# A change to a kernel

A Trainium2 kernel in raw Bass. Each change is traced through the code before it is run; then its result is given, and at the end why.

## The inputs

From the reference program:

~~~python
kernel_name = 'mk_cond_resid_d4_seqx_r4_10edf6'
~~~

The reference program's inputs, by name, type and shape:

~~~text
x: float32 [32, 64, 512]
itok_Bx257_0_4111: int32 [32, 257]
itok_B_37_3939: int32 [32]
itok_B_0_7: int32 [32]
itok_B_0_3: int32 [32]
itok_B_0_6: int32 [32]
L0_cond_Wq: float32 [512, 512]
L0_cond_Wk: float32 [256, 512]
L0_cond_Wv: float32 [256, 512]
L0_cond_Wo: float32 [512, 512]
L0_cond_q_norm_scale: float32 [64]
L0_cond_k_norm_scale: float32 [64]
L0_cond_k_blocks: float32 [4112, 4, 16, 64]
L0_cond_v_blocks: float32 [4112, 4, 16, 64]
L1_cond_weights: float32 [8, 64, 64]
L2_cond_W_base: float32 [512, 512]
L2_cond_Wt: float32 [512, 512]
L2_cond_A: float32 [4, 16, 512]
L2_cond_B_w: float32 [4, 512, 16]
L2_cond_Wp: float32 [512, 512]
L2_cond_scaling: float32 [4]
L3_cond_W: float32 [512, 512]
L3_cond_A: float32 [8, 16, 512]
L3_cond_Bm: float32 [8, 512, 16]
L3_cond_scalings: float32 [8]
~~~

## The kernel

This version passes the check below. Parts that the changes do not touch are left out, as marked.

~~~python
import concourse.bass as bass
from concourse import mybir
from contextlib import ExitStack
import numpy as np
NB, NT, D = 32, 64, 512
G, HD = 4, 64
BLOCK, WINDOW, NSLOT = 16, 256, 257
NPOOL = 16 * NSLOT
TILES = NB // 2
C = D // 128
WS = 21
NW = 5
WK = WS * BLOCK
CH = 3
KP = WK // CH
PAIRS = 2 * KP // BLOCK
SINGLES = KP // BLOCK
PAIR_W = 8 * (PAIRS - 1) + KP
# ... lines 19 to 24 stand in the diff
           [("order", NW * NW * NB), ("off", 1),
            ("pair_times", 1), ("pair_plus", 1), ("even", 1), ("odd", 1), ("pair", PAIR_W), ("single", SINGLE_W), ("ones", NB)],
           [("ident", 128), ("diff", WK), ("hot3", NE3), ("same_u", 128)]]
# ... lines 28 to 32 left out
def constants():
# ... lines 34 to 61 left out
    put("pair", x == 8 * (PAIRS - 1) + off // 2)
    put("single", np.arange(SINGLE_W)[None, :] == 16 * (SINGLES - 1) + off)
# ... lines 64 to 79 stand in the diff
        eng.wait_ge(sem, value)
def build(nc, xt, xtok, kvrows, wkv, wq, wo, qs, ks, w1, wb, wt, a2t, b2t, wpt, s2, w3, a3t, b3t, s3,
          table, kvl, picks, const, constf, constl, out):
    f32, i32, f16, f32r = mybir.dt.float32, mybir.dt.int32, mybir.dt.float16, mybir.dt.float32r
    ALU, ACT, AX = mybir.AluOpType, mybir.ActivationFunctionType, mybir.AxisListType.X
    ctx = ExitStack()
    with ctx:
        def sb(name, shape, dt=f32):
            return ctx.enter_context(nc.sbuf_tensor(name, shape, dt))
        def sem(name):
            return ctx.enter_context(nc.semaphore(name))
# ... lines 91 to 93 left out
        def con(name, rows=128):
            k, c, w = CONST[name]
            return cst[k][0:rows, c:c + w]
# ... lines 97 to 100 left out
        up2_tab = nc.dram_tensor("up2_tab", [NE3 * NE2 * RANK, 512], f32).ap()
        up3_tab = nc.dram_tensor("up3_tab", [NE3 * RANK, 512], f32).ap()
        wide = sb("wide", [128, 2, C, 512])
        wt_s, wpt_s = wide[:, 0], wide[:, 1]
        flat = wide[:].rearrange("p a c n -> p (a c n)")
# ... lines 106 to 112 stand in the diff
        single_rows = windows[0:BLOCK, (NW + 3) * WS * NB:(NW + 3) * WS * NB + 2 * SINGLES * NB].rearrange(
            "p (s k b) -> p s k b", k=2, b=NB)
        scl2, scl3 = sb("scl2", [128, 1]), sb("scl3", [128, 1])
        picks_s = sb("picks_s", [1, 3 * NB], i32)
        kvb = sb("kvb", [128, NB], i32)
# ... lines 118 to 128 left out
        first_slot = sb("first_slot", [NB, 1], i32)
        blk_i = sb("blk_i", [NB, WS], i32)
        blk = sb("blk", [NB, WS])
        cover = sb("cover", [NB, NW * BLOCK], f16)
# ... lines 133 to 139 stand in the diff
            nr[w] = dict(sq=[sb(f"{w}_sq{i}", [128, h, 64]) for i in range(2 if w == "k" else 1)], ss=sb(w + "_ss", [128, h]), ms=sb(w + "_ms", [128, h]),
# ... lines 141 to 154 left out
        def early(name, shape, dt=f32):
            return early_ctx.enter_context(nc.sbuf_tensor(name, shape, dt))
# ... lines 157 to 164 left out
        def setup(name, shape, dt=f32):
            return setup_ctx.enter_context(nc.sbuf_tensor(name, shape, dt))
# ... lines 167 to 188 left out
        cross_s = early("cross_s", [128, NE3, 64])
# ... lines 190 to 207 stand in the diff
        tb = [ctx.enter_context(nc.psum_tensor(f"tb{i}", [128, 512], f32)) for i in range(2)]
        ob = [ctx.enter_context(nc.psum_tensor(f"ob{i}", [128, 512], f32)) for i in range(2)]
        names = """l_const l_few l_late l_table l_kvc l_kv l_scale l_wt l_wpt l_wb l_w3 l_ab3 l_w1 l_scl l_picks
            set_dve blk_ready zeroed tab_ready sin_done slot_ready scale_ready qtab_ready
            blkd_ready blkrow_mm blkrow_ev covered same_ready rows0_ready rows1_ready later_ready lose_mm wcode_ready win_mm rows_ready
# ... lines 213 to 219 stand in the diff
        S = {n: sem(n) for n in names}
        l_wkv = [sem(f"l_wkv{i}") for i in range(C)]
# ... lines 222 to 229 stand in the diff
            waits = [(sem, v if isinstance(v, int) else eng.snap(eng.to_reg(v)))
                     for sem, v in waits if not isinstance(v, int) or v > 0]
            if waits:
                eng.wait_ge(S["l_const"], 16)
                for sem, v in waits:
                    eng.wait_ge(sem, v)
        splits = [(w[0][:, c], w[1][:, c], src[:, c]) for w, src in ((wq_s, wq), (wo_s, wo)) for c in range(C)]
        HALF_A = TILES // 2
        def angle_table(eng, w, n):
            a, b = n // 2, n % 2
            tab, wave = ((costab, cosx), (costab, cosx), (sintab, nsinx), (sintab, sinx))[n]
# ... lines 241 to 243 left out
        def _(sp):
# ... lines 245 to 253 left out
            for w, src in (("q", qs), ("k", ks)):
                sp.dma_start(nscale[w][:], src.partition_broadcast(128)).then_inc(S["l_scale"], 16)
# ... lines 256 to 263 left out
            for n in range(TILES):
# ... lines 265 to 284 left out
                for dst, src, name in pieces[max(n - 1, 0):n] + late_pieces[2 * max(n - HALF_A, 0):2 * max(n - HALF_A + 1, 0)]:
                    sp.dma_start(dst, src).then_inc(S[name], 16)
# ... lines 287 to 293 left out
            sp.dma_start(up3_tab, b3_s[:]).then_inc(S["tabs_stored"], 16)
            def store_up_tables():
                for e in range(NE3 // 2):
                    sp.wait_ge(S["up_ev"], e + 1)
                    sp.dma_start(up2_tab[128 * e:128 * e + 128], up_s[e][:]).then_inc(S["up_stored"], 16)
                sp.wait_ge(S["up_stored"], 16 * NE3 // 2)
            def load_xq(n, before):
                after(sp, S["xq_lo"], before)
                sp.dma_start(xt_s[0][:], xt[n]).then_inc(S["l_xq"], 16)
            def load_picked(t, layer=True, up=True):
                i = t.c % 2
                for u in range(2):
                    n = t.n(2, u)
                    s, e2, e3 = (sp.value_load(picks_s[0:1, n + NB * k:n + NB * k + 1] if isinstance(n, int)
                                               else picks_s[0:1, bass.ds(n + NB * k, 1)], min_val=0, max_val=most)
                                 for k, most in enumerate((7, NE2 - 1, NE3 - 1)))
                    if layer:
                        sp.dma_start(w1i[i][64 * u:64 * u + 64, 64 * u:64 * u + 64], w1_tab[s]).then_inc(l_pick["w1"][i], 16)
# ... lines 312 to 319 stand in the diff
            def tile(t, first, stores, more):
                if first:
# ... lines 322 to 327 left out
                wait_alone(sp, (S["s_mm"], t.b(1, 4, 2)))
# ... lines 329 to 332 left out
                if first:
                    store_up_tables()
                if stores:
# ... lines 336 to 350 stand in the diff
        @block.gpsimd
        def _(pool):
# ... lines 353 to 356 left out
            def root(w, h, value):
                pool.wait_ge(S[w + "_ms"], value)
# ... lines 359 to 367 left out
            P.tensor_tensor(blkd[:], blk[:].unsqueeze(2).to_broadcast([NB, WS, NB]),
                            con("ident", NB)[:, 0:NB].unsqueeze(1).to_broadcast([NB, WS, NB]), ALU.mult).then_inc(S["blkd_ready"], 1)
# ... lines 370 to 390 left out
            for n in range(4):
# ... lines 392 to 394 left out
                if n == 2:
                    pool.wait_ge(S["rows_ready"], 1)
                    fresh = fresh_rows.rearrange("p (s b) -> p s b", b=NB)
                    for k, parity in ((1, "even"), (2, "odd")):
                        P.tensor_scalar(pair_rows[:, :, k, :], fresh[:, 0:PAIRS, :], con(parity, BLOCK), None, ALU.mult)
                    P.tensor_copy(single_rows[:, :, 1, :], fresh[:, PAIRS:WS, :]).then_inc(S["rows1_ready"], 1)
                root("k", 4, n + 4)
            pool.wait_ge(S["l_w1"], 16)
# ... lines 403 to 409 stand in the diff
            kvpairs = kvrows.rearrange("(n a) f -> n (a f)", a=2)
            def gather_pair(t, u, k):
                r, done = t.ring(u + k, 2)
                nc.gpsimd.indirect_dma_start(
                    kv_s[r][:, 0:2, :].rearrange("p a f -> p (a f)"), None, kvpairs,
                    bass.IndirectOffsetOnAxis(ap=idx_b[r][:, 0:1], axis=0),
                    bounds_check=NPOOL * BLOCK // 2 - 1, oob_is_err=False).then_inc(kv_old[r], 16)
            def gather_single(t, u, k):
                r, done = t.ring(u + k, 2)
                nc.gpsimd.indirect_dma_start(
                    kv_s[r][:, 2, :], None, kvrows, bass.IndirectOffsetOnAxis(ap=idx_b[r][:, CH:CH + 1], axis=0),
                    bounds_check=NPOOL * BLOCK - 1, oob_is_err=False).then_inc(kv_old[r], 16)
            def gather_new(t, u, k):
                r, done = t.ring(u + k, CH)
                for c in range(CH):
                    nc.gpsimd.indirect_dma_start(
                        kv_s[r][:, c, :], None, newkv, bass.IndirectOffsetOnAxis(ap=idx_b[r][:, (1, 2, 4)[c]:(1, 2, 4)[c] + 1], axis=0),
                        bounds_check=NB * NT - 1, oob_is_err=False).then_inc(kv_new[r], 16)
            t0 = Tile(0, 0)
# ... lines 429 to 451 stand in the diff
            def lay_over(t, u, k):
# ... lines 453 to 491 stand in the diff
            act.dma_start(cst[0][:], const).then_inc(S["l_const"], 16)
# ... lines 493 to 498 left out
            def key_copy(n):
# ... lines 500 to 502 left out
                nc.scalar.activation(kvo[i][:], gb[n % 2][:], ACT.Copy).then_inc(S["k_copied"], 1)
# ... lines 504 to 514 left out
            def square(n, bank):
                act.wait_ge(S["q_mm"], n)
                nc.scalar.activation(nr["q"]["sq"][0][:], bank[:].rearrange("p (h d) -> p h d", h=8),
                                     ACT.Square).then_inc(S["q_sq"], 1)
            def queries(n, used, bank):
                act.wait_ge(S["qt_mm"], n)
                after(act, S["s_mm"], used)
                nc.scalar.activation(qt_s[:], bank[:], ACT.Copy).then_inc(S["qt_ready"], 1)
# ... lines 523 to 561 left out
            def keys(t, u, k, parts=range(2)):
                for p in parts:
                    act.wait_ge(S["kt_mm"], t.b(u, 2, 2 * k + p + 1))
                    after(act, S["s_mm"], t.b(u, 4, 4 * (k - 1) + 2 * p + 2))
                    nc.scalar.activation(kt_s[p][:], tb[p][:, 0:WK], ACT.Copy).then_inc(S["kt_ev"], 1)
            def exps(t, u, k, g):
                i = (t.part(u) + k) % 2
                act.wait_ge(S["negs_ready"], t.b(u, 4, 4 * k + g + 1))
                after(act, S["pt_mm"], t.b(u, 4, 4 * (k - 2) + g + 1))
                nc.scalar.activation(prob[i][:, g, :], neg_s[:, g, :], ACT.Exp, bias=negmax[:, g:g + 1], scale=-1.0,
                                     accum_out=psum_p[i][:, g:g + 1]).then_inc(S["exp_done"], 1)
            def probs_t(t, u, g):
                act.wait_ge(S["pt_mm"], t.b(u, 4, g + 1))
                after(act, S["pv_mm"], t.b(u, 2, g // 2 - 1))
                nc.scalar.activation(pt_s[g][:], tb[g % 2][0:KP, 0:CH * 128].rearrange("p (c q) -> p c q", c=CH),
                                     ACT.Copy).then_inc(S["pt_ev"], 1)
            def attn_out(t, u):
                act.wait_ge(S["pv_mm"], t.b(u, 2, 2))
                after(act, S["wo_mm"], t.n(1, 0))
                nc.scalar.activation(ot_s[0][:, :, 64 * u:64 * u + 64],
                                     ob[u][:, 0:256].rearrange("p (k t) -> p k t", k=4), ACT.Copy).then_inc(S["ot_hi"], 1)
            def copy_bank(src, dst, ready, value, done):
                act.wait_ge(S[ready], value)
                nc.scalar.activation(dst, src, ACT.Copy).then_inc(S[done], 1)
            def layer1(t):
                copy_bank(gb[1][:].rearrange("p (c t) -> p c t", c=C), x2t[:], "l1_mm", t.n(1, 0), "x2_ready")
            def layer1_high(t):
                copy_bank(x2t[:], x2s[0][:], "x2_ready", t.n(1, 0), "x2_hi")
            def layer3(t):
                act.wait_ge(S["out_mm"], t.n(1, 0))
                act.wait_ge(S["stored"], t.n(16, 0))
                nc.scalar.activation(xo[:], gb[0][:], ACT.Copy).then_inc(S["xo_ready"], 1)
            def tile(t, first, last, more):
# ... lines 595 to 638 stand in the diff
            exps(Tile(0, 0), 0, 0, 1)
            evac(down3_s[:].rearrange("p e c r -> p c e r"),
                 gb[0][:].rearrange("p (c e r) -> p c e r", c=C, e=NE3), "down3_mm", "down3_ev")
            exps(Tile(0, 0), 0, 0, 2)
            exps(Tile(0, 0), 0, 0, 3)
# ... lines 644 to 656 stand in the diff
        @block.vector
        def _(dve):
# ... lines 659 to 675 left out
            V.scalar_tensor_tensor(code[:], wt_tok[:], con("code", NB), cover[:], ALU.add, ALU.mult).then_inc(S["covered"], 1)
# ... lines 677 to 697 left out
            V.tensor_scalar(turns[:], turns[:], -1.0, float(np.pi / 2), ALU.mult, ALU.add).then_inc(S["tab_ready"], 1)
# ... lines 699 to 702 left out
            dve.wait_ge(S["sin_done"], 1)
# ... lines 704 to 710 stand in the diff
                dve.wait_ge(done("sq"), value)
                V.reduce_sum(k["ss"][:], k["sq"][sq][:], AX).then_inc(done("ss"), 1)
                dve.wait_ge(done("ss"), value)
                V.tensor_scalar(k["ms"][:], k["ss"][:], 1.0 / HD, 1e-6, ALU.mult, ALU.add).then_inc(done("ms"), 1)
# ... lines 715 to 720 stand in the diff
                                ALU.mult).then_inc(done("t2"), 1)
                if midway:
                    midway()
                dve.wait_ge(done("t2"), value)
# ... lines 725 to 729 left out
                dve.wait_ge(done("rstd"), value)
                dve.wait_ge(done("n"), value)
                V.tensor_tensor(dst, k["t1"][:], k["rstd"][:].unsqueeze(2).to_broadcast([128, h, 64]),
                                ALU.mult).then_inc(done("rot"), 1)
# ... lines 734 to 739 left out
                V.tensor_tensor(lo, stage[i % STAGES][:], hi.bitcast(f32), ALU.subtract).then_inc(S["split_lo"], 1)
# ... lines 741 to 749 stand in the diff
            for j in range(NW - 2):
# ... lines 751 to 755 left out
            V.tensor_tensor(later[:], same[:, :, (WS - NW) * NB:], con("order", NB).rearrange("p (j e) -> p j e", j=NW),
                            ALU.mult).then_inc(S["later_ready"], 1)
# ... lines 758 to 760 left out
            V.scalar_tensor_tensor(wcode[:], tb[0][0:NB, 0:NW * BLOCK], 0.0, code[:], ALU.is_equal, ALU.mult).then_inc(S["wcode_ready"], 1)
# ... lines 762 to 771 left out
            for n in range(5, 12):
                key_tile(n)
# ... lines 774 to 780 stand in the diff
                    split_low(n - 5)
            link(V.tensor_scalar(start[:], k0f[:], -16.0, con("wpos"), ALU.mult, ALU.add))
# ... lines 783 to 786 left out
            def m23_low(c, bank):
                dve.wait_ge(S["m23_hi"], c + 1)
                V.tensor_tensor(m23_s[1][:, c], bank[:], m23_s[0][:, c].bitcast(f32), ALU.subtract).then_inc(S["m23_lo"], 1)
# ... lines 790 to 792 left out
            def make_mask(t, u, k):
# ... lines 794 to 796 left out
                V.scalar_tensor_tensor(m[:], con("diff"), col(band), con("diff"), ALU.subtract, ALU.mult).then_inc(S["mask_band"], 1)
                dve.wait_ge(S["mask_band"], t.b(u, 1, k + 1))
                V.tensor_scalar(m[:], m[:], col(limit), -NEG, ALU.is_gt, ALU.mult).then_inc(S["mask_ready"], 1)
            def scores(t, u, k, heads=range(G)):
                dve.wait_ge(S["mask_ready"], t.b(u, 1, k + 1))
                for g in heads:
                    wait_alone(dve, (S["s_mm"], t.b(u, 4, 4 * k + g + 1)),
                               (S["exp_done"], t.b(u, 4, 4 * (k - 1) + g + 1)))
                    V.tensor_tensor_reduce(out=neg_s[:, g, :], in0=sbk[g % 2][:, 0:WK], in1=mask[(t.part(u) + k) % 2][:],
                                           scale=-1.0 / 16, scalar=3.0e38, op0=ALU.add, op1=ALU.min,
                                           accum_out=negmax[:, g:g + 1]).then_inc(S["negs_ready"], 1)
            def inverse(t, u, k, p):
                i = (t.part(u) + k) % 2
                dve.wait_ge(S["exp_done"], t.b(u, 4, 4 * k + 2 * p + 2))
                V.reciprocal(rinv[i][:, 2 * p:2 * p + 2], psum_p[i][:, 2 * p:2 * p + 2]).then_inc(S["rinv_ready"], 1)
            def norm(t, u, k, heads):
                i = (t.part(u) + k) % 2
                dve.wait_ge(S["rinv_ready"], t.b(u, 2, 2 * k + heads[0] // 2 + 1))
                for g in heads:
                    V.tensor_scalar(prob[i][:, g, :], prob[i][:, g, :], rinv[i][:, g:g + 1], None, ALU.mult).then_inc(S["prob_ready"], 1)
            def attn_residual(t):
                dve.wait_ge(S["wo_mm"], t.n(1, 0))
                dve.wait_ge(S["l_xtok"], t.n(16, 0))
                V.tensor_tensor(x1[:], gb[1][:], xtok_s[:], ALU.add).then_inc(S["x1_ready"], 1)
            def split_x2(t):
                dve.wait_ge(S["x2_hi"], t.n(1, 0))
                V.tensor_tensor(x2s[1][:], x2t[:], x2s[0][:].bitcast(f32), ALU.subtract).then_inc(S["x2_lo"], 1)
            def split_attn(t, u):
                dve.wait_ge(S["ot_hi"], t.b(u, 1, 1))
                V.tensor_tensor(ot_s[1][:, :, 64 * u:64 * u + 64], ob[u][:, 0:256].rearrange("p (k t) -> p k t", k=4),
# ... lines 827 to 866 stand in the diff
                if not last:
                    make_mask(t, 1, 1)
                    make_mask(t, 1, 2)
                    scores(t, 1, 1, (0, 1))
                split_attn(t, 1)
                if not last:
                    scores(t, 1, 1, (2, 3))
                    inverse(t, 1, 1, 0)
            def carry(e):
                dve.wait_ge(S["up2_ev"], 1)
                dve.wait_ge(S["up_mm"], e + 1)
                V.scalar_tensor_tensor(up_s[e][:], (gb[1], ob[1], gb[0], ob[1])[e][:], scl2[:], up2_s[:],
                                       ALU.mult, ALU.add).then_inc(S["up_ev"], 1)
            t0 = Tile(0, 0)
            make_mask(t0, 0, 0)
            make_mask(t0, 0, 1)
# ... lines 883 to 895 stand in the diff
        @block.tensor
        def _(pe):
            mm = nc.tensor.matmul
            def dense(bank, lhs, rhs, more=None):
                for c in range(C):
                    last = mm(bank, lhs(c), rhs(c), start=(c == 0), stop=(c == C - 1 and more is None))
                return last
            def dense3(bank, lhs, rhs, low, more=False, begun=None):
                for c in range(C):
                    for b in range(2):
                        last = mm(bank, lhs(0, c), rhs(b, c), start=(c == 0 and b == 0), stop=False)
                        if begun and c == 0 and b == 0:
                            last.then_inc(begun, 1)
# ... lines 909 to 937 left out
                        lay_index(index_from + c)
# ... lines 939 to 945 stand in the diff
                for k in range(4):
                    last = nc.tensor.transpose(o[:, k // 2, k % 2], qrot[:, 128 * k:128 * k + 128], ident)
                last.then_inc(S["qt_mm"], 1)
# ... lines 949 to 1010 left out
            def carried(e):
# ... lines 1012 to 1032 left out
            def scores(t, u, k, heads):
                if (t.part(u) + k) % 2 == 0 and heads[0] == 0:
                    pe.wait_ge(S["qt_ready"], t.n(1, (u + k) // 2 + 1))
                for g in heads:
                    p, h = g // 2, g % 2
                    if h == 0:
                        pe.wait_ge(S["kt_ev"], t.b(u, 2, 2 * k + p + 1))
                    after(pe, S["negs_ready"], t.b(u, 4, 4 * k + g - 1))
                    v = (u + k) % 2
                    half_rows = slice(64 * h, 64 * h + 64)
                    mm(sbk[h][:, 0:WK], qt_s[half_rows, 256 * p + 128 * v:256 * p + 128 * v + 128], kt_s[p][half_rows, :],
                       start=True, stop=True).then_inc(S["s_mm"], 1)
            def probs_t(t, u, g, last_batch):
                i = t.part(u) % 2
                if g >= 2:
                    pe.wait_ge(S["pt_ev"], t.b(u, 4, g - 1))
                elif last_batch:
                    pe.wait_ge(S["pt_ev"], t.b(u, 4, g - 1))
                else:
                    pe.wait_ge(S["kt_ev"], t.b(u, 2, 2 + g + 1))
                pe.wait_ge(S["prob_ready"], t.b(u, 4, g + 1))
                for c in range(CH):
                    last = nc.tensor.transpose(tb[g % 2][0:KP, 128 * c:128 * c + 128], prob[i][:, g, KP * c:KP * c + KP], ident)
                last.then_inc(S["pt_mm"], 1)
            def values(t, u, p):
# ... lines 1058 to 1060 left out
                for c in range(CH):
                    for h in range(2):
                        g = 2 * p + h
                        last = mm(ob[u][64 * h:64 * h + 64, 128 * p:128 * p + 128], kv_s[r][:, c, 256 + 64 * g:320 + 64 * g],
                                  pt_s[g][:, c, :], start=(c == 0), stop=(c == CH - 1))
                last.then_inc(S["pv_mm"], 1)
            def project(t, more=True):
# ... lines 1068 to 1077 stand in the diff
                picked(t, "w1", 32)
                for c in range(C):
                    last = mm(gb[1][:, 128 * c:128 * c + 128], x1[:, 128 * c:128 * c + 128], w1i[(t.c + 1) % 2][:], start=True, stop=True)
                last.then_inc(S["l1_mm"], 1)
# ... lines 1082 to 1088 stand in the diff
                pe.wait_ge(S["x2_hi"], t.n(1, 0))
                dense3(gb[0][:], lambda p, c: x2s[p][:, c, :], lambda p, c: m23_s[p][:, c, :],
# ... lines 1091 to 1139 stand in the diff
                    pe.wait_ge(S["up_ev"], NE3 // 2)
                values(t, 1, 0)
# ... lines 1142 to 1145 left out
            t0 = Tile(0, 0)
# ... lines 1147 to 1156 left out
            dense(gb[1][:], lambda c: up2t_s[:, c, :, :].rearrange("p a r -> p (a r)"),
                  lambda c: w3_s[:, c, :]).then_inc(S["up2_mm"], 1)
            pe.wait_ge(S["m23_lo"], C)
            dense(ob[1][:, 0:64], lambda c: a3_s[:, c, :], lambda c: up2t_s[:, c, 0, :]).then_inc(S["cross_mm"], 1)
# ... lines 1161 to 1171 stand in the diff
            layer3(end, False)
            layer3_ranks(end)
# ... lines 1174 to 1220 left out
~~~

## The check

Each version is built for the chip and then run in the instruction-level simulator with its race detector on. The run must end, and the outputs must be finite and agree with the reference within bounds. A version can fail by a data race, a semaphore race, a deadlock, NaN or inf, wrong values, a read of memory that it has not written, or a refusal by the build. The simulator fills memory that was never written with NaN and refuses most reads of bytes that still belong to an earlier tile.

## Change 1, to the kernel above

~~~diff
--- before.py
+++ after.py
@@ -19,6 +19,7 @@
 SINGLE_W = 16 * (SINGLES - 1) + KP
 NE2, NE3, RANK = 4, 8, 16
 STAGES = 3
+RING = 8
 NONE = 4096
 NEG = 1.0e30
 _WIDTHS = [[("inv", 32), ("tpos", 1), ("wpos", 1), ("win", 1), ("toff", NW * BLOCK), ("code", 1)],
@@ -64,16 +65,16 @@
     put("ones", np.ones((NB, NB)))
     return t
 class Tile:
-    def __init__(self, j, c):
-        self.j, self.c = j, c
+    def __init__(self, j, c, size=4):
+        self.j, self.c, self.size = j, c, size
     def n(self, per, plus):
-        return self.j * (2 * per) + (per * self.c + plus)
+        return self.j * (self.size * per) + (per * self.c + plus)
     def part(self, u):
         return 2 * self.c + u
     def b(self, u, per, plus):
-        return self.j * (4 * per) + (per * self.part(u) + plus)
+        return self.j * (2 * self.size * per) + (per * self.part(u) + plus)
     def ring(self, u, pieces):
-        q, r = divmod(self.part(u), 4)
+        q, r = divmod(self.part(u), RING)
         return r, self.j * (16 * pieces) + 16 * pieces * (q + 1)
 def after(eng, sem, value):
     if not isinstance(value, int) or value > 0:
@@ -106,7 +107,6 @@
         prob = [flat[:, G * WK * i:G * WK * (i + 1)].rearrange("p (g k) -> p g k", g=G) for i in range(2)]
         neg_s = flat[:, 2 * G * WK:3 * G * WK].rearrange("p (g k) -> p g k", g=G)
         windows = sb("windows", [128, 4 * CH * 512])
-        kv_s = [windows[0:KP, CH * 512 * i:CH * 512 * (i + 1)].rearrange("p (c n) -> p c n", c=CH) for i in range(4)]
         same = windows[0:NB, 0:NW * WS * NB // 2].bitcast(f16).rearrange("p (j n) -> p j n", j=NW)
         fresh_rows = windows[0:BLOCK, NW * WS * NB:(NW + 1) * WS * NB]
         pair_rows = windows[0:BLOCK, (NW + 1) * WS * NB:(NW + 3) * WS * NB].rearrange("p (s k b) -> p s k b", k=CH, b=NB)
@@ -133,7 +133,7 @@
         code = sb("code", [NB, NW * BLOCK])
         wcode = sb("wcode", [NB, NW * BLOCK], f16)
         idx_all = sb("idx_all", [KP, NB, 2 + CH], i32)
-        idx_b = [sb(f"idx_b{i}", [KP, 2 + CH], i32) for i in range(4)]
+        idx_b = [sb(f"idx_b{i}", [KP, 2 + CH], i32) for i in range(RING)]
         xt_s = [sb("xt_s0", [128, C, 128])]
         nr = {}
         for w, h in (("q", 8), ("k", 4)):
@@ -190,18 +190,21 @@
         a2_s = early("a2_s", [128, C, 64])
         b2_s = early("b2_s", [128, C, 64])
         early_ctx.close()
+        windows_more = sb("windows_more", [128, 4 * CH * 512])
+        kv_s = [w[0:KP, CH * 512 * i:CH * 512 * (i + 1)].rearrange("p (c n) -> p c n", c=CH)
+                for w in (windows, windows_more) for i in range(4)]
         up_s = [sb(f"up_s{i}", [128, 512]) for i in range(NE3 // 2)]
+        kt_s = [sb(f"kt_s{p}", [128, WK]) for p in range(2)]
+        mask = [sb(f"mask{i}", [128, WK]) for i in range(2)]
         xtok_s = sb("xtok_s", [128, 512])
         down_sel = [sb(f"down_sel{i}", [128, C, 64]) for i in range(2)]
-        up_sel = [sb(f"up_sel{i}", [64, 512]) for i in range(2)]
-        kt_s = [sb(f"kt_s{p}", [128, WK]) for p in range(2)]
-        mask = [sb(f"mask{i}", [128, WK]) for i in range(2)]
         pt_s = [sb(f"pt_s{i}", [KP, CH, 128]) for i in range(G)]
+        up_sel = [sb(f"up_sel{i}", [128, 512]) for i in range(2)]
         ot_s = [sb(f"ot_{w}", [128, 4, 128], f32r) for w in ("hi", "lo")]
         x1 = sb("x1", [128, 512])
         x2t = sb("x2t", [128, C, 128])
         x2s = [sb(f"x2_{w}", [128, C, 128], f32r) for w in ("hi", "lo")]
-        zm = sb("zm", [64, 128])
+        zm = sb("zm", [128, 128])
         xo = sb("xo", [128, 512])
         gb = [ctx.enter_context(nc.psum_tensor(f"gb{i}", [128, 512], f32)) for i in range(2)]
         sbk = [ctx.enter_context(nc.psum_tensor(f"sbk{i}", [128, 512], f32)) for i in range(2)]
@@ -213,7 +216,7 @@
             idx_mm idx_ready down2_mm down2_ev down3_mm down3_ev up2t_mm up2t_ev up2_mm up2_ev cross_mm cross_ev cross_ready
             wb_ident w3_ident w1_ident m23_mm m23_hi m23_lo b3_scaled up_mm up_ev up_stored tabs_stored split_hi split_lo
             ka_mm k_sq k_copied k_ss k_ms k_rstd k_t2 k_n k_rot
-            q_begun q_mm q_sq q_ss q_ms q_rstd q_n q_t2 q_rot qt_mm qt_ready l_xq xq_hi xq_lo
+            wo_begun q_mm q_sq q_ss q_ms q_rstd q_n q_t2 q_rot qt_mm qt_ready l_xq xq_hi xq_lo
             kt_mm kt_ev s_mm mask_band mask_ready negs_ready exp_done rinv_ready prob_ready
             pt_mm pt_ev pv_mm ot_hi ot_lo idx_copied
             wo_mm x1_ready l_xtok l1_mm x2_hi x2_lo x2_ready z_mm z_ready out_mm xo_ready stored""".split()
@@ -222,8 +225,8 @@
         l_stage = [sem(f"l_stage{i}") for i in range(STAGES)]
         l_xt = [sem(f"l_xt{i}") for i in range(4)]
         kv_stored = [sem(f"kv_stored{i}") for i in range(4)]
-        kv_old = [sem(f"kv_old{i}") for i in range(4)]
-        kv_new = [sem(f"kv_new{i}") for i in range(4)]
+        kv_old = [sem(f"kv_old{i}") for i in range(RING)]
+        kv_new = [sem(f"kv_new{i}") for i in range(RING)]
         l_pick = {w: [sem(f"l_pick_{w}{i}") for i in range(2)] for w in ("w1", "down", "up")}
         block = ctx.enter_context(nc.Block())
         def wait_alone(eng, *waits):
@@ -312,8 +315,9 @@
                         sp.dma_start(down_sel[i][:, :, 32 * u:32 * u + 16], down2_tab[e2]).then_inc(l_pick["down"][i], 16)
                         sp.dma_start(down_sel[i][:, :, 32 * u + 16:32 * u + 32], down3_tab[e3]).then_inc(l_pick["down"][i], 16)
                     if up:
-                        sp.dma_start(up_sel[i][32 * u:32 * u + 16], up2_tab[bass.ds(e3 * 64 + e2 * 16, 16)]).then_inc(l_pick["up"][i], 16)
-                        sp.dma_start(up_sel[i][32 * u + 16:32 * u + 32], up3_tab[bass.ds(e3 * 16, 16)]).then_inc(l_pick["up"][i], 16)
+                        for p in (32 * u, 64 + 32 * u):
+                            sp.dma_start(up_sel[i][p:p + 16], up2_tab[bass.ds(e3 * 64 + e2 * 16, 16)]).then_inc(l_pick["up"][i], 16)
+                            sp.dma_start(up_sel[i][p + 16:p + 32], up3_tab[bass.ds(e3 * 16, 16)]).then_inc(l_pick["up"][i], 16)
             def store_out(n, ready):
                 sp.wait_ge(S["xo_ready"], ready)
                 sp.dma_start(out[n], xo[:]).then_inc(S["stored"], 16)
@@ -336,15 +340,15 @@
                     store_out(t.n(1, -2), t.n(1, -1))
                 after(sp, S["out_mm"], t.n(1, -1))
                 load_picked(t, layer=not first)
-            tile(Tile(0, 0), True, False, True)
-            tile(Tile(0, 1), False, False, True)
-            tile(Tile(0, 2), False, True, True)
+            tile(Tile(0, 0, 2), True, False, True)
+            tile(Tile(0, 1, 2), False, False, True)
+            tile(Tile(0, 2, 2), False, True, True)
             with sp.Fori(0, TILES // 2 - 3) as j:
                 for c in (3, 4):
-                    tile(Tile(j, c), False, True, True)
-            tile(Tile(TILES // 2 - 2, 1), False, True, True)
-            tile(Tile(TILES // 2 - 2, 2), False, True, False)
-            tile(Tile(TILES // 2 - 1, 1), False, True, False)
+                    tile(Tile(j, c, 2), False, True, True)
+            tile(Tile(0, TILES - 3, 2), False, True, True)
+            tile(Tile(0, TILES - 2, 2), False, True, False)
+            tile(Tile(0, TILES - 1, 2), False, True, False)
             store_out(TILES - 2, TILES - 1)
             store_out(TILES - 1, TILES)
             sp.wait_ge(S["stored"], 16 * (TILES + 1))
@@ -403,7 +407,7 @@
             P.tensor_tensor(w1_s[:], w1_s[:], con("ident", 64)[:, 0:64].unsqueeze(1).to_broadcast([64, 8, 64]),
                             ALU.add).then_inc(S["w1_ident"], 1)
             def copy_index(t, u, k):
-                i = (t.part(u) + k) % 4
+                i = (t.part(u) + k) % RING
                 n = t.b(u, 1, k)
                 src = idx_all[:, n:n + 1, :] if isinstance(n, int) else idx_all[:, bass.ds(n, 1), :]
                 nc.gpsimd.tensor_copy(idx_b[i][:], src.rearrange("p a k -> p (a k)")).then_inc(S["idx_copied"], 1)
@@ -429,23 +433,25 @@
             for n in range(7, 11):
                 root("k", 4, n + 1)
             pool.wait_ge(S["idx_ready"], 1)
-            for k in range(4):
+            for k in range(6):
                 copy_index(t0, 0, k)
             for n in range(11, TILES):
                 root("k", 4, n + 1)
                 if n == 11:
                     root("q", 8, 1)
                 if n == 12:
-                    pool.wait_ge(S["idx_copied"], 4)
+                    pool.wait_ge(S["idx_copied"], 6)
                     gather_pair(t0, 0, 0)
-                    gather_single(t0, 0, 0)
                 elif n == 13:
-                    gather_pair(t0, 0, 1)
-                elif n == 14:
-                    gather_single(t0, 0, 1)
-                if n == 14:
                     add_identity(wb_s, ("l_wb", 16 * C), "wb_ident")
                     add_identity(w3_s, ("l_w3", 16 * C), "w3_ident")
+                elif n == 14:
+                    gather_single(t0, 0, 0)
+                elif n == 15:
+                    gather_pair(t0, 0, 1)
+            gather_single(t0, 0, 1)
+            gather_pair(t0, 0, 2)
+            gather_single(t0, 0, 2)
             pool.wait_ge(S["l_scl"], 48)
             pool.wait_ge(S["l_ab3"], 32)
             P.tensor_scalar(b3_s[:], b3_s[:], scl3[:], 1.0, ALU.mult, ALU.mult).then_inc(S["b3_scaled"], 1)
@@ -453,39 +459,44 @@
                 r, done = t.ring(u + k, 2)
                 wait_alone(pool, (kv_old[r], done))
                 gather_new(t, u, k)
-            def slot(t, u, b_left):
-                if u == 0 and b_left >= 2:
-                    wait_alone(pool, (S["kt_mm"], t.b(0, 2, 4)))
-                    lay_over(t, 0, 2)
-                    if b_left >= 3:
-                        wait_alone(pool, (S["idx_copied"], t.b(0, 1, 4)), (S["pv_mm"], t.b(0, 2, 0)), (S["q_begun"], t.n(1, 2)))
-                if u == 1 and b_left >= 1:
+            def slots(t, left):
+                if left >= 4:
+                    wait_alone(pool, (S["wo_begun"], t.n(1, 0)), (S["pv_mm"], t.b(0, 2, -4)), (S["idx_copied"], t.b(0, 1, 6)))
+                    lay_over(t, 0, 3)
+                    if left >= 6:
+                        gather_pair(t, 0, 5)
+                    if left >= 7:
+                        copy_index(t, 0, 6)
+                if left >= 2:
                     root("q", 8, t.n(1, 2))
-                if u == 1 and b_left >= 2:
-                    wait_alone(pool, (S["pt_mm"], t.b(1, 4, 2)))
-                    lay_over(t, 1, 2)
-                    if b_left >= 3:
-                        wait_alone(pool, (S["idx_copied"], t.b(1, 1, 4)), (S["pv_mm"], t.b(1, 2, 0)))
-                if b_left >= 3:
-                    gather_pair(t, u, 3)
-                    gather_single(t, u, 3)
-                if b_left >= 4:
-                    copy_index(t, u, 4)
+                if left >= 6:
+                    wait_alone(pool, (S["s_mm"], t.b(1, 4, 4)))
+                    gather_single(t, 0, 5)
+                if left >= 7:
+                    wait_alone(pool, (S["kt_mm"], t.b(0, 2, 6)), (S["pv_mm"], t.b(0, 2, -2)), (S["idx_copied"], t.b(0, 1, 7)))
+                    gather_pair(t, 0, 6)
+                    gather_single(t, 0, 6)
+                if left >= 5:
+                    wait_alone(pool, (S["qt_mm"], t.n(1, 2)))
+                    lay_over(t, 0, 4)
+                if left >= 8:
+                    copy_index(t, 0, 7)
             for i in range(4):
                 pool.wait_ge(kv_stored[i], 16 * TILES // 4)
             for k in range(2):
                 lay_over(t0, 0, k)
-            gather_pair(t0, 0, 2)
-            gather_single(t0, 0, 2)
-            slot(t0, 0, NB - 1)
-            slot(t0, 1, NB - 2)
-            with pool.Fori(0, TILES // 2 - 2) as j:
-                for c in (1, 2):
-                    for u in range(2):
-                        slot(Tile(j, c), u, 4)
-            for c in (1, 2, 3):
-                for u in range(2):
-                    slot(Tile(TILES // 2 - 2, c), u, 2 * (3 - c) + 1 - u)
+            gather_pair(t0, 0, 3)
+            gather_single(t0, 0, 3)
+            lay_over(t0, 0, 2)
+            pool.wait_ge(S["cross_mm"], 1)
+            gather_pair(t0, 0, 4)
+            gather_single(t0, 0, 4)
+            slots(t0, NB)
+            with pool.Fori(0, 3) as j:
+                for c in range(1, 5):
+                    slots(Tile(j, c), 8)
+            for c in range(1, 3):
+                slots(Tile(3, c), 8 - 2 * c)
         @block.scalar
         def _(act):
             act.dma_start(kvb[:], kvl.partition_broadcast(128)).then_inc(S["l_kv"], 16)
@@ -595,44 +606,43 @@
                 if not first:
                     exps(t, 0, 0, 2)
                     exps(t, 0, 0, 3)
+                if not last:
+                    square(t.n(1, 2), gb[0])
                 probs_t(t, 0, 0)
                 probs_t(t, 0, 1)
                 if first:
                     act.wait_ge(S["up2_mm"], 1)
                     act.wait_ge(S["l_scl"], 48)
                     nc.scalar.activation(up2_s[:], gb[1][:], ACT.Copy, scale=scl2[:]).then_inc(S["up2_ev"], 1)
-                if not last:
-                    square(t.n(1, 2), gb[0])
                 exps(t, 0, 1, 0)
-                if not first:
-                    layer1(t)
                 probs_t(t, 0, 2)
                 probs_t(t, 0, 3)
                 exps(t, 0, 1, 1)
                 if not first:
-                    layer1_high(t)
+                    layer1(t)
                 if not last:
                     keys(t, 1, 1)
+                if not first:
+                    layer1_high(t)
                 attn_out(t, 0)
                 exps(t, 0, 1, 2)
-                exps(t, 0, 1, 3)
                 probs_t(t, 1, 0)
                 probs_t(t, 1, 1)
+                exps(t, 0, 1, 3)
+                if not last:
+                    queries(t.n(1, 2), t.b(1, 4, 4), gb[1])
                 if more:
                     xq_high(t.n(1, 3), xt_s[0], t.n(16, 48))
+                if not first:
+                    layer3(t)
                 probs_t(t, 1, 2)
                 probs_t(t, 1, 3)
                 if not last:
-                    queries(t.n(1, 2), t.b(1, 4, 4), gb[1])
-                if not first:
-                    layer3(t)
-                if not last:
                     exps(t, 1, 1, 0)
+                    exps(t, 1, 1, 1)
                 attn_out(t, 1)
                 if not last:
-                    keys(t, 1, 2, (0,))
-                    exps(t, 1, 1, 1)
-                    keys(t, 1, 2, (1,))
+                    keys(t, 1, 2)
             act.sem_inc(S["stored"], 16)
             keys(Tile(0, 0), 0, 0)
             exps(Tile(0, 0), 0, 0, 0)
@@ -644,13 +654,13 @@
             evac(cross[:], ob[1][:, 0:64], "cross_mm", "cross_ev")
             keys(Tile(0, 0), 0, 1)
             tile(Tile(0, 0), True, False, True)
-            with act.Fori(0, TILES // 2 - 2) as j:
-                for c in (1, 2):
+            with act.Fori(0, 3) as j:
+                for c in range(1, 5):
                     tile(Tile(j, c), False, False, True)
-            tile(Tile(TILES // 2 - 2, 1), False, False, True)
-            tile(Tile(TILES // 2 - 2, 2), False, False, False)
-            tile(Tile(TILES // 2 - 1, 1), False, True, False)
-            end = Tile(TILES // 2, 0)
+            tile(Tile(3, 1), False, False, True)
+            tile(Tile(3, 2), False, False, False)
+            tile(Tile(3, 3), False, True, False)
+            end = Tile(4, 0)
             layer1(end)
             layer1_high(end)
             layer3(end)
@@ -704,7 +714,7 @@
             for n in range(4):
                 last = angle_table(V, "k", n)
             link(last)
-            def norm_rotate(w, h, src, dst, tab, value, sq, gate=None, midway=None, between=None):
+            def norm_rotate(w, h, src, dst, tab, value, sq, gate=None, before=None, midway=None, between=None):
                 def done(step):
                     return S[w + "_" + step]
                 k = nr[w]
@@ -715,6 +725,8 @@
                 cos, sin = (x[w][:, tab:tab + 1, :] if isinstance(tab, int) else x[w][:, bass.ds(tab, 1), :] for x in (costab, sintab))
                 if w == "k":
                     dve.wait_ge(S["k_copied"], value)
+                if before:
+                    before()
                 V.tensor_tensor(k["t1"][:], src, cos.to_broadcast([128, h, 64]), ALU.mult)
                 V.tensor_tensor(k["t2"][:, :, 0:32], src[:, :, 32:64], sin[:, :, 0:32].to_broadcast([128, h, 32]), ALU.mult)
                 V.tensor_tensor(k["t2"][:, :, 32:64], src[:, :, 0:32], sin[:, :, 32:64].to_broadcast([128, h, 32]),
@@ -741,9 +753,9 @@
             def split_xq(count, src):
                 dve.wait_ge(S["xq_hi"], count)
                 V.tensor_tensor(xq_s[1][:], src[:], xq_s[0][:].bitcast(f32), ALU.subtract).then_inc(S["xq_lo"], 1)
-            def query_tile(t, plus, midway, between, bank):
+            def query_tile(t, plus, before, midway, between, bank):
                 norm_rotate("q", 8, bank[:].rearrange("p (h d) -> p h d", h=8), qrot[:].rearrange("p (h d) -> p h d", h=8),
-                            t.n(1, plus), t.n(1, plus + 1), 0, midway=midway, between=between,
+                            t.n(1, plus), t.n(1, plus + 1), 0, before=before, midway=midway, between=between,
                             gate=lambda: after(dve, S["qt_mm"], t.n(1, plus)))
             dve.wait_ge(S["blkrow_ev"], 2)
             brow = blkrow[:].rearrange("p s b -> p (s b)")
@@ -774,7 +786,7 @@
                 if n - 5 < len(splits):
                     split_low(n - 5)
             dve.wait_ge(S["qtab_ready"], 1)
-            query_tile(Tile(0, 0), 0, None, None, sbk[0])
+            query_tile(Tile(0, 0), 0, None, None, None, sbk[0])
             for n in range(12, TILES):
                 key_tile(n)
                 if n - 5 < len(splits):
@@ -827,40 +839,40 @@
                                 ot_s[0][:, :, 64 * u:64 * u + 64].bitcast(f32), ALU.subtract).then_inc(S["ot_lo"], 1)
             def own_ranks(t):
                 dve.wait_ge(S["z_mm"], t.n(1, 0))
-                V.tensor_tensor(zm[:], ob[1][0:64, 0:128], con("same_u", 64), ALU.mult).then_inc(S["z_ready"], 1)
+                V.tensor_tensor(zm[:], ob[1][:, 0:128], con("same_u"), ALU.mult).then_inc(S["z_ready"], 1)
             def tile(t, first, last, more):
                 norm(t, 0, 0, (0, 1))
                 if first:
                     dve.wait_ge(S["cross_ev"], 1)
                     V.tensor_tensor(cross_s[:], cross[:].unsqueeze(1).to_broadcast([128, NE3, 64]),
                                     con("hot3").unsqueeze(2).to_broadcast([128, NE3, 64]), ALU.mult).then_inc(S["cross_ready"], 1)
-                else:
-                    attn_residual(t)
                 inverse(t, 0, 0, 1)
                 norm(t, 0, 0, (2, 3))
-                scores(t, 0, 1, (0, 1))
+                if not first:
+                    attn_residual(t)
+                def before():
+                    scores(t, 0, 1, (0, 1))
                 def midway():
                     inverse(t, 0, 1, 0)
                     norm(t, 0, 1, (0, 1))
-                    scores(t, 0, 1, (2, 3))
                 def between():
                     if first:
                         carry(0)
                         carry(1)
-                    else:
-                        split_x2(t)
-                    inverse(t, 0, 1, 1)
-                    norm(t, 0, 1, (2, 3))
                 if last:
+                    before()
                     midway()
-                    between()
                 else:
-                    query_tile(t, 1, midway, between, gb[0])
+                    query_tile(t, 1, before, midway, between, gb[0])
+                scores(t, 0, 1, (2, 3))
                 if first:
                     carry(2)
                     carry(3)
                 else:
+                    split_x2(t)
                     own_ranks(t)
+                inverse(t, 0, 1, 1)
+                norm(t, 0, 1, (2, 3))
                 split_attn(t, 0)
                 if more:
                     split_xq(t.n(1, 3), xt_s[0])
@@ -883,13 +895,13 @@
             scores(t0, 0, 0)
             inverse(t0, 0, 0, 0)
             tile(t0, True, False, True)
-            with dve.Fori(0, TILES // 2 - 2) as j:
-                for c in (1, 2):
+            with dve.Fori(0, 3) as j:
+                for c in range(1, 5):
                     tile(Tile(j, c), False, False, True)
-            tile(Tile(TILES // 2 - 2, 1), False, False, True)
-            tile(Tile(TILES // 2 - 2, 2), False, False, False)
-            tile(Tile(TILES // 2 - 1, 1), False, True, False)
-            end = Tile(TILES // 2, 0)
+            tile(Tile(3, 1), False, False, True)
+            tile(Tile(3, 2), False, False, False)
+            tile(Tile(3, 3), False, True, False)
+            end = Tile(4, 0)
             attn_residual(end)
             split_x2(end)
             own_ranks(end)
@@ -939,7 +951,7 @@
             def queries(count, bank):
                 pe.wait_ge(S["xq_hi"], count)
                 dense3(bank[:], lambda p, c: xq_s[p][:, c, :], lambda p, c: wq_s[p][:, c, :],
-                       (S["xq_lo"], count), begun=S["q_begun"]).then_inc(S["q_mm"], 1)
+                       (S["xq_lo"], count)).then_inc(S["q_mm"], 1)
             def queries_t(n, bank):
                 pe.wait_ge(S["q_rot"], n)
                 o = bank[:].rearrange("p (a v q t) -> p a q v t", a=2, v=2, q=2)
@@ -1068,10 +1080,10 @@
                 pe.wait_ge(S["qt_ready"], t.n(1, 1) if more else TILES)
                 pe.wait_ge(S["ot_hi"], t.b(0, 1, 0))
                 dense3(gb[1][:], lambda p, c: ot_s[p][:, c, :], lambda p, c: wo_s[p][:, c, :],
-                       (S["ot_lo"], t.b(0, 1, 0))).then_inc(S["wo_mm"], 1)
+                       (S["ot_lo"], t.b(0, 1, 0)), begun=S["wo_begun"]).then_inc(S["wo_mm"], 1)
             def picked(t, w, each):
                 count = (each * (t.n(1, -1) // 2 + 1) if isinstance(t.j, int)
-                         else t.j * each + each * ((t.c - 1) // 2 + 1))
+                         else t.j * (t.size // 2 * each) + each * ((t.c - 1) // 2 + 1))
                 pe.wait_ge(l_pick[w][(t.c + 1) % 2], count)
             def layer1(t):
                 pe.wait_ge(S["x1_ready"], t.n(1, 0))
@@ -1082,7 +1094,12 @@
             def ranks(t):
                 pe.wait_ge(S["x2_ready"], t.n(1, 0))
                 picked(t, "down", 64)
-                dense(ob[1][0:64, 0:128], lambda c: down_sel[(t.c + 1) % 2][:, c], lambda c: x2t[:, c, :]).then_inc(S["z_mm"], 1)
+                for c in range(C // 2):
+                    for h in range(2):
+                        k = C // 2 * h + c
+                        last = mm(ob[1][64 * h:64 * h + 64, 0:128], down_sel[(t.c + 1) % 2][:, k], x2t[:, k, :],
+                                  start=(c == 0), stop=(c == C // 2 - 1))
+                last.then_inc(S["z_mm"], 1)
             def layer3(t, queries_in_bank):
                 if queries_in_bank:
                     pe.wait_ge(S["q_t2"], t.n(1, 2))
@@ -1091,49 +1108,48 @@
                        (S["x2_lo"], t.n(1, 0)), more=True)
             def layer3_ranks(t):
                 pe.wait_ge(S["z_ready"], t.n(1, 0))
-                picked(t, "up", 64)
+                picked(t, "up", 128)
                 mm(gb[0][:], zm[:], up_sel[(t.c + 1) % 2][:], start=False, stop=True).then_inc(S["out_mm"], 1)
             def tile(t, first, last):
                 if not first:
                     project(t)
-                probs_t(t, 0, 0, False)
-                probs_t(t, 0, 1, False)
                 if not last:
                     if first:
                         pe.wait_ge(S["down3_ev"], 1)
                     queries(t.n(1, 2), gb[0])
+                probs_t(t, 0, 0, False)
+                probs_t(t, 0, 1, False)
                 scores(t, 0, 1, (0, 1))
+                probs_t(t, 0, 2, False)
+                probs_t(t, 0, 3, False)
+                scores(t, 0, 1, (2, 3))
                 if first:
                     carried(0)
                     carried(1)
                 else:
                     layer1(t)
-                probs_t(t, 0, 2, False)
-                probs_t(t, 0, 3, False)
-                scores(t, 0, 1, (2, 3))
-                if not first:
-                    ranks(t)
                 if not last:
                     keys_t(t, 1, 1)
                 values(t, 0, 0)
                 values(t, 0, 1)
+                if not first:
+                    ranks(t)
                 probs_t(t, 1, 0, last)
                 probs_t(t, 1, 1, last)
-                if first:
-                    carried(2)
-                    carried(3)
-                else:
-                    layer3(t, not last)
-                probs_t(t, 1, 2, last)
-                probs_t(t, 1, 3, last)
                 if not last:
                     if not first:
                         pe.wait_ge(S["x2_ready"], t.n(1, 0))
                     else:
                         pe.wait_ge(S["up_ev"], 1)
                     queries_t(t.n(1, 2), gb[1])
-                if not first:
+                if first:
+                    carried(2)
+                    carried(3)
+                else:
+                    layer3(t, not last)
                     layer3_ranks(t)
+                probs_t(t, 1, 2, last)
+                probs_t(t, 1, 3, last)
                 if not last:
                     scores(t, 1, 1, (0, 1))
                 if first:
@@ -1161,11 +1177,13 @@
             pe.wait_ge(S["split_lo"], len(splits))
             keys_t(t0, 0, 1)
             tile(t0, True, False)
-            with pe.Fori(0, TILES // 2 - 1) as j:
-                for c in (1, 2):
+            with pe.Fori(0, 3) as j:
+                for c in range(1, 5):
                     tile(Tile(j, c), False, False)
-            tile(Tile(TILES // 2 - 1, 1), False, True)
-            end = Tile(TILES // 2, 0)
+            tile(Tile(3, 1), False, False)
+            tile(Tile(3, 2), False, False)
+            tile(Tile(3, 3), False, True)
+            end = Tile(4, 0)
             project(end, False)
             layer1(end)
             ranks(end)
~~~

### Trace

1. The diff hunk by hunk.
 - `RING = 8` replaces a ring of 4.
 - `Tile` gets `size=4`; `n`, `b` and `ring` scale with it.
 - `kv_s` moves to after `early_ctx.close()`, half in `windows` and half in the new `windows_more`.
 - `idx_b`, `kv_old` and `kv_new` grow to 8.
 - `up_sel` and `zm` grow to 128 partitions; some buffers are reordered.
 - `q_begun` is replaced by `wo_begun`.
 - SP: `up_sel` is loaded twice, and tiles get `size` 2.
 - Pool: 6 index copies up front, gathers reordered, `slot` becomes `slots`.
 - ACT, DVE and PE: tile bodies reordered, loops of 3 trips by 4 tiles.
 - DVE: a `before` hook in `norm_rotate`.
 - PE: `ranks` is split in two halves on partitions 0-63 and 64-127 of `ob[1]`, and `layer3_ranks` waits `picked(t, "up", 128)`.

2. Do the tile numbers still cover 0 to 15? TILES = 16. SP: 0, 1, 2, then `Fori(0, 5)` with 2j + c for c in 3, 4, which is 3 to 12, then 13, 14, 15. ACT, DVE and PE: 0, then 4j + c for j < 3 and c in 1..4, which is 1 to 12, then Tile(3,1), (3,2), (3,3) = 13, 14, 15, and `end` = Tile(4,0) = 16. Pool: 0, 1 to 12, then 13 and 14. All engines agree.

3. `ring`: a trip of j advances 8 parts, so each of 8 slots is visited once per trip and its semaphore rises by 16 × pieces. `self.j * (16 * pieces) + 16 * pieces * (q + 1)` gives exactly that; part 14 with j = 0 is slot 6, second visit, 64 for two pieces. Correct.

4. `picked` in the loop: the integer form gives each × ((n−1)//2 + 1). With n = 4j + c this is each × (2j + (c−1)//2 + 1), and the new code has `t.j * (t.size // 2 * each)` = 2j × each. Equal. For "up", one tile now issues 2 (u) × 2 (p) × 2 DMAs × 16 = 128, which is what the wait asks. "down" stays 64. Rows p = 0, 32, 64, 96 of 32 each cover all 128 of `up_sel`.

5. The split in `ranks`: halves write partitions 0-63 and 64-127 of `ob[1]`. The PSUM page of the Trainium skill says that a first matmul clears the bits of its bank on the quadrants it writes, so the second half's start does not clear the first half's sum. `zm` then multiplies by `con("same_u")` over 128 rows. Whether rows 64-127 of that constant hold the mask is in a left-out `put` line; open.

6. `windows_more` is taken after `early_ctx.close()` and so can share bytes with early buffers such as `cross_s`. Gathers into slot 4 come after `pool.wait_ge(S["cross_mm"], 1)`, yet `cross_s` is written later, by DVE in tile 0. Whether slots 4 to 7 share those bytes depends on allocations in left-out lines. The space total cannot be formed either. Both open.

7. Now the Pool stream by batch. Initial copies: `for k in range(6)` gives batches 0 to 5, with `idx_copied` = 6. Gathers before `slots`: 0, 1, 2, 3, 4. `lay_over`: 0, 1, 2. Each `slots(t, left)` of tile n then handles `lay_over` 2n+3 and 2n+4, gathers 2n+5 and 2n+6, copies 2n+6 and 2n+7.
 - Tile 0, left 32: copies 6, 7, so `idx_copied` ends at 8. The first wait asks 6 and the later one 7; both are met.
 - Tile 6 (j = 1, c = 2): the first wait is 8 + 4 + 6 = 18. Copies so far are 6 + 2 × 6 = 18. Met.
 - Tile 12 (j = 2, c = 4), left 8: copies 30 and 31. Total 6 + 13 × 2 = 32, every column of `idx_all`.
 - Tile 13, Tile(3,1), left 6: the first wait is 24 + 2 + 6 = 32, met. Gather 31 and `lay_over` 29, 30 follow. `left >= 7` and `left >= 8` fail, so no copy is made.

8. Tile 14, `slots(Tile(3, 2), 4)`. Does its first wait fit the final count? `if left >= 4:` is true, and `wait_alone(pool, (S["wo_begun"], t.n(1, 0)), (S["pv_mm"], t.b(0, 2, -4)), (S["idx_copied"], t.b(0, 1, 6)))` runs whole; the index wait is not under the inner `if left >= 6:`. `b(0, 1, 6)` = 3 × 8 + (4 + 6) = 34. The value is an int above 0, so the filter in `wait_alone` keeps it and issues `wait_ge(idx_copied, 34)`.

9. Can anything raise `idx_copied` to 34? The printed increment is the one in `copy_index`, one per copy. The old code is consistent with that count: it waited `t.b(u, 1, 4)` only under `b_left >= 3`, hence at most 32. Column 32 or 33 of `idx_all`, shape `[KP, NB, 2 + CH]`, does not exist. So the semaphore stops at 32 and Pool stays at this wait.

10. What depends on Pool afterwards? The rest of that call: `lay_over(t, 0, 3)`, batch 31's new rows, and `root("q", 8, t.n(1, 2))` = root 16. DVE's `query_tile` of tile 14 waits `q_rstd`, which that root gives, so `q_rot` never reaches 16. PE stops at `queries_t(16, gb[1])`, ACT at `qt_mm` 16, SP at the last `stored`. No engine can release Pool, so this is a standstill on every schedule.

11. Remaining places, in brief. The other waits in `slots` match their producers: `s_mm` asks 8n + 8, reached by `scores(t, 0, 1, ...)`; `kt_mm` asks 4n + 6, reached by `keys_t(t, 1, 1)`; `qt_mm` asks n + 2, reached by `queries_t` in the same tile. `lay_over` 2n+4 after that is not held back by anything Pool still owes. `wo_begun` asks n, raised once per `project`; `project` of tile n needs only the earlier tile's results. `before` puts the DVE scores after `q_sq`, and PE issues `queries` first, so no cycle arises there.

12. Weighing. The wait for 34 on a semaphore that ends at 32 is certain once the simulation reaches tile 14. Overlap of `windows_more` with early buffers (a race) and lack of space (a refusal) would be met earlier, but the printed lines do not show either. A wrong mask in `same_u` could appear only in outputs that are never completed. The forecast is a hang near the end of the run, with Pool waiting for `idx_copied`.

Verdict before the run: it deadlocks (chance of passing: 3 in 100).

### Result

The version deadlocked.

~~~text
DeadlockException: Deadlock detected!
simulate(): machine quiescent with 13 timeline(s) still parked — deadlock:
  The program has branches, so an instruction said to be still to come may never run.
  Core 0: PL is stuck at I-2066 (EventSemaphore, just before kernel.py:429): idx_copied (Sem198) is 32 and must be >= 34. Everything found on this core that adds to it has run; PL I-2014 (TensorCopy, kernel.py:413) is the last in program order.
  Core 0: PE is stuck at I-6041 (Matmult, kernel.py:959): q_rot (Sem178) is 15 and must be >= 16. DVE I-4344 (TensorTensor, kernel.py:744) would add 1, but comes 1 instruction after I-4343, where DVE is stuck.
  Core 0: SP is stuck at I-1287 (EventSemaphore, just before kernel.py:336): s_mm (Sem186) is 120 and must be >= 126. PE I-6076 (Matmult, kernel.py:1055) would add 1, but comes 28 instructions after I-6041, where PE is stuck; 7 more instructions would add to it.
  Core 0: ACT is stuck at I-2922 (EventSemaphore, just before kernel.py:582): negs_ready (Sem189) is 118 and must be >= 119. DVE I-6595 (ISA, kernel.py:817) would add 1, but comes 5 instructions after I-4343, where DVE is stuck; 9 more instructions would add to it.
  Core 0: DVE is stuck at I-4343 
~~~

## Trying a fix

Steps 8 and 9 found it: PL has `idx_copied` at 32 and needs 34, the `t.b(0, 1, 6)` of `slots(Tile(3, 2), 4)`. Only `gather_pair(t, 0, 5)` needs that count, so the wait belongs under `left >= 6`; the `left >= 7` wait is already guarded.

~~~diff
--- before.py
+++ after.py
@@ -462,7 +462,8 @@
             def slots(t, left):
                 if left >= 4:
-                    wait_alone(pool, (S["wo_begun"], t.n(1, 0)), (S["pv_mm"], t.b(0, 2, -4)), (S["idx_copied"], t.b(0, 1, 6)))
+                    wait_alone(pool, (S["wo_begun"], t.n(1, 0)), (S["pv_mm"], t.b(0, 2, -4)))
                     lay_over(t, 0, 3)
                     if left >= 6:
+                        wait_alone(pool, (S["idx_copied"], t.b(0, 1, 6)))
                         gather_pair(t, 0, 5)
                     if left >= 7:
~~~

Tile 13 still waits for 32 before gathering batch 31. Tile 14 makes no gather of old rows, so it passes to `lay_over(t, 0, 3)` and root 16, which lets DVE, PE, ACT and SP go on. The index columns of batch 31 were already waited for in tile 13. Wrong values remain the main risk: rows 64-127 of `same_u` rest on a left-out line, and no output comparison has been reached. A pass is likelier than not. Chance of passing: 77 in 100.

The patched version passed the check.

The pass confirms that the wait for 34 caused the hang and that `same_u` and `windows_more` hold in the simulator; the patched version was not run on a chip. The patch cures the fault and gives up nothing of the change. One claim is too narrow: "Only `gather_pair(t, 0, 5)` needs that count". `gather_single(t, 0, 5)` reads the same `idx_b` slot; it comes later on Pool, also under `left >= 6`. The forecast's doubt about `same_u` rested on a left-out line.

## Why change 1 failed

A semaphore wait ends only if the increments that still run can reach its value; the debugging page of the Trainium skill counts unsatisfiable semaphore waits among the causes of a hang. Before the change `b_left >= 3` guarded both the index wait, `t.b(0, 1, 4)` or `t.b(1, 1, 4)`, and the gathers after it, so the wait vanished with its gathers at the tail. A chip would hang too (not run).

The trace in hindsight. Steps 7 to 9 decided it.

Step 1 is wrong that `ring` scales with `size`: its new divisor is `RING`, and it never reads `self.size`. This does not touch the verdict.

Step 10 is false twice. "ACT at `qt_mm` 16": ACT is at `negs_ready` >= 119, which is 112 + 7, `exps(t, 0, 1, 2)`, earlier in the tile than `queries`. "SP at the last `stored`": SP is at `s_mm` >= 126, which is 4 × 31 + 2, the wait `t.b(1, 4, 2)` of tile 15.

The doubts of steps 5 and 6, `same_u` and `windows_more`, rested on left-out lines. The patched version keeps both as they are and passes the check, which settles them for the simulator only.

To carry over. When a wait is moved under a wider tail guard, evaluate it for the last tiles and compare it with the total the increments can reach. Where that total falls short, the wait belongs under the guard of the access that needs it; a wait that stands earlier, as tile 13's does for batch 31, can serve a later access under another guard.
